# A change to a kernel

A Trainium2 kernel in raw Bass. Each change is traced through the code before it is run; then its result is given, and at the end why.

## The reference

~~~python
import numpy as np
import jax
import jax.numpy as jnp
def _softmax(x, axis=-1):
    return jax.nn.softmax(x, axis=axis)
def _gelu(x):
    return jax.nn.gelu(x, approximate=True)
def _silu(x):
    return jax.nn.silu(x)
def _sigmoid(x):
    return jax.nn.sigmoid(x)
def _layernorm(x, axis=-1, eps=1e-05):
    m = jnp.mean(x, axis=axis, keepdims=True)
    v = jnp.var(x, axis=axis, keepdims=True)
    return (x - m) / jnp.sqrt(v + eps)
def _scatter_add(tgt, idx, src, axis=0):
    return tgt.at[idx].add(src)
def _segment_sum(src, seg, n):
    return jax.ops.segment_sum(src, seg, n)
kernel_name = 'mk_rec_standalone_d1_rec_r8_17ae1a'
def setup_inputs(seed: int=0):
    np.random.seed(seed)
    _w = jnp.asarray
    def _rec_inputs():
        import jax
        import jax.numpy as jnp
        _rk = jax.random.key(seed)
        r_x = -0.000104943 + 0.999951 * jax.random.normal(jax.random.fold_in(_rk, 1), (1024, 24, 1024), jnp.float32)
        return r_x
    r_x = _rec_inputs()
    def _L0_rec_setup():
        import jax, jax.numpy as jnp
        import numpy as np
        B = 1024
        T = 24
        S = 1024
        key = jax.random.key(seed)
        k1, k2, k3, k4, k5 = jax.random.split(key, 5)
        x = jax.random.normal(k1, (B, T, S), dtype=jnp.float32)
        W1 = jax.random.normal(k2, (S, T), dtype=jnp.float32) * (1.0 / np.sqrt(T))
        b1 = jax.random.normal(k3, (S,), dtype=jnp.float32) * 0.01
        W2 = jax.random.normal(k4, (S, S), dtype=jnp.float32) * (1.0 / np.sqrt(S))
        b2 = jax.random.normal(k5, (S,), dtype=jnp.float32) * 0.01
        return {'x': x, 'W1': W1, 'b1': b1, 'W2': W2, 'b2': b2}
    _L0_rec_all = _L0_rec_setup()
    _L0_rec_in = {k: v for k, v in _L0_rec_all.items() if k in ('W1', 'b1', 'W2', 'b2')}
    del _L0_rec_all
    return {'r_x': r_x, 'L0_rec_W1': _L0_rec_in['W1'], 'L0_rec_b1': _L0_rec_in['b1'], 'L0_rec_W2': _L0_rec_in['W2'], 'L0_rec_b2': _L0_rec_in['b2']}
def reference(r_x, L0_rec_W1, L0_rec_b1, L0_rec_W2, L0_rec_b2):
    import jax
    import jax.numpy as jnp
    def _L0_rec_ref(x, W1, b1, W2, b2):
        import jax, jax.numpy as jnp
        import numpy as np
        B = 1024
        T = 24
        S = 1024
        h = jax.nn.sigmoid(jnp.einsum('bts,st->bs', x, W1) + b1)
        return h @ W2.T + b2
    y = _L0_rec_ref(r_x, L0_rec_W1, L0_rec_b1, L0_rec_W2, L0_rec_b2)
    return y
_drawn_inputs = setup_inputs
def setup_inputs(seed=0):
    import zlib
    import numpy as np
    out = dict(_drawn_inputs(seed))
    spreads = {}
    factors = {'L0_rec_b1': 8.0, 'L0_rec_b2': 3.149}
    for name, (base, spread) in spreads.items():
        noise = np.random.default_rng([zlib.crc32(name.encode()), seed]).standard_normal(out[name].shape)
        drawn = base * np.exp(spread * noise) if base else spread * noise
        out[name] = jnp.asarray(drawn.astype(out[name].dtype))
    for name, factor in factors.items():
        out[name] = (out[name] * factor).astype(out[name].dtype)
    return out
~~~

## The kernel

This version passes the check below. Lines that stand in the diff are not repeated here, as marked.

~~~python
from contextlib import ExitStack
import concourse.bass as bass
from concourse import mybir
F32 = mybir.dt.float32
F32R = mybir.dt.float32r
ALU = mybir.AluOpType
# ... lines 7 to 20 stand in the diff
    JT = BANK // P
    SC = S // P
    OH = O // BANK
# ... lines 24 to 57 stand in the diff
    with ExitStack() as ctx:
        def sb(name, shape, dt=F32):
            return ctx.enter_context(nc.sbuf_tensor(name, shape, dt))
        def sem(name):
# ... lines 62 to 68 stand in the diff
        acc = sb("acc", [P, CMAX, BANK])
        h = sb("h", [P, CMAX, BANK])
# ... lines 71 to 77 stand in the diff
        ident = sb("ident", [P, P])
        xbank = [ctx.enter_context(nc.psum_tensor(f"xbank{n}", [P, BANK], F32)) for n in range(XBANKS)]
        pbank = [ctx.enter_context(nc.psum_tensor(f"pbank{n}", [P, BANK], F32)) for n in range(2)]
        x_loaded = [sem(f"x_loaded{n}") for n in range(RING)]
        nat_loaded = [sem(f"nat_loaded{n}") for n in range(NATS)]
        w2_loaded = [sem(f"w2_loaded{n}") for n in range(OH)]
# ... lines 84 to 89 stand in the diff
        set_kept = sem("set_kept")
        w2_turned = sem("w2_turned")
        w_hi_ready = sem("w_hi_ready")
        w_lo_ready = sem("w_lo_ready")
# ... lines 94 to 100 stand in the diff
        tail_hi = sem("tail_hi")
# ... lines 102 to 155 stand in the diff
        @block.tensor
# ... lines 157 to 180 stand in the diff
                if q == 0:
                    pe.wait_ge(b1_loaded, 16)
                    pe.transpose(pbank[0][:, 0:SC], b1row[:, :], ident[0:SC, 0:SC]).then_inc(set_turned, 1)
# ... lines 184 to 189 stand in the diff
                mm.then_inc(set_turned, 1)
            def turn_w2(m):
# ... lines 192 to 229 stand in the diff
                for v in range(len(units[i])):
                    turn_unit(i, v)
                    if i == 0 and v in SETS:
                        turn_set(SETS[v])
                    if i == 0 and v in W2S:
                        turn_w2(W2S[v])
# ... lines 236 to 288 stand in the diff
                    add_unit(i, v)
                    if i == 0 and v - 2 in W2S:
# ... lines 291 to 327 stand in the diff
            def sigmoid(i, c, rows):
# ... lines 329 to 338 stand in the diff
                        nc.scalar.copy(y[:, j, cols], pbank[n % 2][:, :]).then_inc(part_kept, 1)
                if i == 2:
                    for j in range(JT):
                        act.wait_ge(y_added, OH * (j + 1))
# ... lines 343 to 403 stand in the diff
    import concourse.bacc as bacc
    from concourse.bass_utils import run_bass_kernel_spmd as run
    nc = bacc.Bacc("TRN2", target_bir_lowering=False, num_devices=1)
    arrays, args = {}, []
    for name in _INS:
        a = np.ascontiguousarray(inputs[name])
        arrays[f"in_{name}"] = a
        args.append(nc.dram_tensor(f"in_{name}", a.shape, mybir.dt.from_np(a.dtype), kind="ExternalInput").ap())
    rows, cols = inputs["r_x"].shape[0], inputs["L0_rec_W2"].shape[0]
    args.append(nc.dram_tensor("out_y", (rows, cols), F32, kind="ExternalOutput").ap())
    rec_kernel(nc, *args)
    r = run(nc, [arrays], core_ids=[0])
    return r.results[0]["out_y"]
~~~

## The check

Each version is built for the chip and then run in the instruction-level simulator with its race detector on. The run must end, and the outputs must be finite and agree with the reference within bounds. A version can fail by a data race, a semaphore race, a deadlock, NaN or inf, wrong values, a read of memory that it has not written, or a refusal by the build. The simulator fills memory that was never written with NaN and refuses most reads of bytes that still belong to an earlier tile. The race detector takes semaphore waits and drains, with what follows from them, as order. Queue order serves between TensorE's matmuls and transposes, except in the row-tile case below; on another engine it does not order a compute instruction's write after an earlier compute instruction's read, whatever the distance. It also counts as data races, when nothing orders them, two engines on one PSUM bank and 32-partition quadrant, reads included; two matmuls from different row tiles of one tiling mode into one bank and quadrant; and two Pool instructions in which different Q7 cores both read or both write the same 16 partitions, the cores being counted from each operand's start partition. A wait on an engine's compute instruction covers its earlier compute instructions. Most reads of SBUF or PSUM bytes last written under another tensor's name are refused, padding included.

## Change 1, to the kernel above

~~~diff
--- before.py
+++ after.py
@@ -7,14 +7,14 @@
 ACT = mybir.ActivationFunctionType
 P = 128
 BANK = 512
-NK = 4
 STAGES = (
-    (0, 4, 0, 4, (2, 4, 10, 14), "keep"),
-    (0, 4, 4, 4, (0, 3, 10, 14), "last"),
-    (4, 4, 0, 3, (0, 3, 10, 14), "keep"),
-    (4, 4, 3, 3, (0, 3, 10, 14), "add"),
-    (4, 4, 6, 2, (0, 3, 10, 14), "last"),
+    (0, 4, 0, 4, 4, (2, 6, 9, 13, 17), "keep"),
+    (0, 4, 4, 4, 6, (0, 3, 6, 9, 12, 15), "last"),
+    (4, 4, 0, 3, 6, (0, 3, 6, 9, 12, 15), "keep"),
+    (4, 4, 3, 3, 6, (0, 3, 6, 9, 12, 15), "add"),
+    (4, 4, 6, 2, 5, (0, 2, 5, 8), "last"),
 )
+SPLIT = 6
 def rec_kernel(nc, x, W1, b1, W2, b2, out):
     B, T, S = x.shape
     O = W2.shape[0]
@@ -24,34 +24,47 @@
     NS = len(STAGES)
     LAST = NS - 1
     CMAX = 4
-    RING = 6
-    NATS = 2
+    RING = 5
+    NATS = 3
     XBANKS = 6
     assert (B, T, S, O) == (2 * BANK, 24, 1024, 1024)
-    tiles = [s[1] for s in STAGES]
     chunks = [s[3] for s in STAGES]
-    wide = [n * P for n in tiles]
-    fate = [s[5] for s in STAGES]
+    pools = [s[4] for s in STAGES]
+    fate = [s[6] for s in STAGES]
+    NK0, NK = pools[0], max(pools)
+    HALF = JT // 2
     units = []
-    for n in chunks:
-        order = [("x", t, c) for t in range(NK, T - 2) for c in range(n)]
-        order += [("n", 0, c) for c in range(n)]
-        order += [("x", t, c) for t in range(T - 2, T) for c in range(n)]
+    for i in range(NS):
+        order = [("x", t, c, 0, JT) for t in range(pools[i], T - 2) for c in range(chunks[i])]
+        order += [("n", 0, c, 0, JT) for c in range(chunks[i])]
+        order += [("x", t, c, 0, JT) for t in range(T - 2, T) for c in range(chunks[i])]
+        if i == LAST:
+            order = [("x", t, c, 0, JT) for t in range(pools[i], T - SPLIT) for c in range(chunks[i])]
+            order += [("n", 0, c, 0, JT) for c in range(chunks[i])]
+            order += [("x", t, c, 0, HALF) for t in range(T - SPLIT, T) for c in range(chunks[i])]
+            order += [("x", t, c, HALF, HALF) for t in range(T - SPLIT, T) for c in range(chunks[i])]
         units.append(order)
+    HALF_UNITS = SPLIT * chunks[LAST]
     first_unit = [sum(len(o) for o in units[:i]) for i in range(NS)]
-    UNITS = sum(len(o) for o in units)
-    first_h = [sum(chunks[:i]) for i in range(NS)]
-    outs = [OH * n for n in tiles]
-    first_out = [sum(outs[:i]) for i in range(NS)]
-    kept_at = [sum(n for n, f in zip(outs[:i], fate) if f == "keep") for i in range(NS)]
-    added_at = [sum(n for n, f in zip(outs[:i], fate) if f != "keep") for i in range(NS)]
+    groups = [(i, 0, JT) for i in range(LAST)] + [(LAST, 0, HALF), (LAST, HALF, HALF)]
+    first_h = [sum(chunks[i] for i, _, _ in groups[:g]) for g in range(NS + 1)]
+    outs = [OH * nj for _, _, nj in groups]
+    first_out = [sum(outs[:g]) for g in range(NS + 1)]
+    gfate = [fate[i] for i, _, _ in groups]
+    kept_at = [sum(n for n, f in zip(outs[:g], gfate) if f == "keep") for g in range(NS + 1)]
+    added_at = [sum(n for n, f in zip(outs[:g], gfate) if f != "keep") for g in range(NS + 1)]
     item_of, item_end = {}, []
     for i in range(NS):
-        for t in range(NK, T):
-            item_of[i, t] = len(item_end)
-            item_end.append(first_unit[i] + units[i].index(("x", t, chunks[i] - 1)))
-    def chunk_end(i, c):
-        return first_unit[i] + max(v for v, (_, _, cc) in enumerate(units[i]) if cc == c) + 1
+        for v, (kind, t, c, j0, _) in enumerate(units[i]):
+            if kind == "x" and c == chunks[i] - 1:
+                item_of[i, t, j0] = len(item_end)
+                item_end.append(first_unit[i] + v)
+    pool_ts = [(i, k) for i in range(NS) for k in range(pools[i])]
+    first_nat = [sum(pools[:i]) for i in range(NS)]
+    def sum_turned(i):
+        return first_unit[i] + max(v for v, u in enumerate(units[i]) if u[0] == "n") + 1
+    def chunk_end(i, c, j0):
+        return first_unit[i] + max(v for v, u in enumerate(units[i]) if u[2] == c and u[3] <= j0) + 1
     x_v = x.rearrange("(j p) t s -> p j t s", p=P)
     out_v = out.rearrange("(j p) o -> p j o", p=P)
     w2_v = W2.rearrange("(h j p) s -> h p j s", p=P, j=JT)
@@ -62,7 +75,6 @@
             return ctx.enter_context(nc.semaphore(name))
         ring = sb("ring", [P, RING, JT, BANK])
         nat = sb("nat", [P, NATS, JT, BANK])
-        nsum = sb("nsum", [P, JT, BANK])
         w_hi = sb("w_hi", [P, SC, O], F32R)
         w_lo = sb("w_lo", [P, SC, O], F32R)
         y = sb("y", [P, JT, O])
@@ -71,7 +83,8 @@
         h_hi = sb("h_hi", [P, CMAX, BANK], F32R)
         h_lo = sb("h_lo", [P, CMAX, BANK], F32R)
         w1all = sb("w1all", [P, NK, S])
-        b2all = sb("b2all", [P, O])
+        b2x = sb("b2x", [P, O], F32R)
+        ones = sb("ones", [P, P], F32R)
         w1 = sb("w1", [P, SC * T])
         b1row = sb("b1row", [SC, P])
         b1col = sb("b1col", [P, SC])
@@ -84,6 +97,10 @@
         w1_loaded = sem("w1_loaded")
         b1_loaded = sem("b1_loaded")
         b2_loaded = sem("b2_loaded")
+        b2_zeroed = sem("b2_zeroed")
+        b2_rounded = sem("b2_rounded")
+        b2_ready = sem("b2_ready")
+        ones_ready = sem("ones_ready")
         ident_zeroed = sem("ident_zeroed")
         ident_ready = sem("ident_ready")
         set_turned = sem("set_turned")
@@ -94,7 +111,7 @@
         unit_turned = sem("unit_turned")
         unit_added = sem("unit_added")
         nat_weighed = sem("nat_weighed")
-        nat_freed = sem("nat_freed")
+        nat_added = sem("nat_added")
         h_ready = sem("h_ready")
         h_hi_ready = sem("h_hi_ready")
         h_lo_ready = sem("h_lo_ready")
@@ -102,54 +119,64 @@
         tail_lo = sem("tail_lo")
         out_summed = sem("out_summed")
         part_kept = sem("part_kept")
-        b2_added = sem("b2_added")
         y_added = sem("y_added")
         group_stored = sem("group_stored")
         stored = sem("stored")
         block = ctx.enter_context(nc.Block())
-        def out_half(i, n):
+        def out_half(g, n):
             j, oh = divmod(n, OH)
-            return j, (STAGES[i][0] + j) % JT, slice(oh * BANK, (oh + 1) * BANK)
+            return groups[g][1] + j, slice(oh * BANK, (oh + 1) * BANK)
+        def steps_of(g):
+            return 3 * chunks[groups[g][0]] + (gfate[g] == "keep")
         def steps_due(i, v):
-            steps = outs[i - 1] * 3 * chunks[i - 1]
-            lead = 10 * JT // tiles[i]
-            span = (len(units[i]) * 4) // 5 - lead
+            steps = outs[i - 1] * steps_of(i - 1)
+            lead = chunks[i]
+            span = len(units[i]) * 4 // 5 - lead if i < LAST else (len(units[i]) - 2 * HALF_UNITS) * 4 // 5 - lead
             return max(0, min(steps, -(-(v - lead + 1) * steps // span)))
+        def half_due(v):
+            lead = len(units[LAST]) - HALF_UNITS + HALF_UNITS // 2
+            return max(0, v - lead + 1) * 2
         def outs_due(i, v):
-            return steps_due(i, v) // (3 * chunks[i - 1])
-        SETS = {4 + q: q for q in range(1 + NK)}
-        SETS.update({38 + 2 * q: 1 + NK + q for q in range(NK)})
+            return steps_due(i, v) // steps_of(i - 1)
+        EARLY, SETN = 1 + NK0, 1 + 2 * NK
+        SETS = {4 + q: q for q in range(EARLY)}
+        SETS.update({38 + 2 * q: EARLY + q for q in range(SETN - EARLY)})
+        ROWS = [(0, k) for k in range(NK0)] + [(1, k) for k in range(NK)] + [(0, k) for k in range(NK0, NK)]
         W2S = {14 + 3 * m if m < SC else 58 + 3 * (m - SC): m for m in range(OH * SC)}
         @block.sync
         def _(sp):
             sp.dma_start(w1[:, :].rearrange("p (c t) -> p c t", t=T),
                          W1.rearrange("(c p) t -> p c t", p=P)).then_inc(w1_loaded, 16)
             m = 0
-            for i, (j0, nj, c0, n, places, _) in enumerate(STAGES):
+            for i, (j0, _, c0, n, _, places, _) in enumerate(STAGES):
                 cols = slice(c0 * P, (c0 + n) * P)
-                for at in range(T):
-                    before = sum(p < at for p in places)
-                    t = before if at in places else NK + at - before
-                    src = x_v[:, j0:j0 + nj, t, cols]
+                loads = [(t, tj) for kind, t, c, tj, _ in units[i] if kind == "x" and c == 0]
+                for at, (t, tj) in enumerate(loads):
                     if at in places:
-                        if m >= NATS:
-                            sp.wait_ge(nat_freed, m - NATS + 1)
-                        sp.dma_start(nat[:, m % NATS, :nj, :n * P], src).then_inc(nat_loaded[m % NATS], 16)
+                        s, k = pool_ts[m]
+                        if m >= NATS and pool_ts[m - NATS][1] < pools[pool_ts[m - NATS][0]] - 1:
+                            sp.wait_ge(nat_added, m - NATS + 1 - pool_ts[m - NATS][0])
+                        elif m >= NATS:
+                            sp.wait_ge(unit_turned, sum_turned(pool_ts[m - NATS][0]))
+                        sj, sc, sn = STAGES[s][0], STAGES[s][2], STAGES[s][3]
+                        sp.dma_start(nat[:, m % NATS, :, :sn * P],
+                                     x_v[:, sj:sj + JT, k, sc * P:(sc + sn) * P]).then_inc(nat_loaded[m % NATS], 16)
                         m += 1
-                    else:
-                        q = item_of[i, t]
-                        if q >= RING:
-                            sp.wait_ge(unit_turned, item_end[q - RING] + 1)
-                        sp.dma_start(ring[:, q % RING, :nj, :n * P], src).then_inc(x_loaded[q % RING], 16)
+                    q = item_of[i, t, tj]
+                    nj = JT if tj == 0 and (i, t, HALF) not in item_of else HALF
+                    if q >= RING:
+                        sp.wait_ge(unit_turned, item_end[q - RING] + 1)
+                    sp.dma_start(ring[:, q % RING, :nj, :n * P],
+                                 x_v[:, j0 + tj:j0 + tj + nj, t, cols]).then_inc(x_loaded[q % RING], 16)
                     if i == 0 and at == 1:
                         sp.dma_start(y[:, :, :], w2_v[0]).then_inc(w2_loaded[0], 16)
-                    if i == 0 and at == 17:
+                    if i == 0 and at == 13:
                         sp.wait_ge(w2_turned, SC)
                         sp.dma_start(y[:, :, :], w2_v[1]).then_inc(w2_loaded[1], 16)
-            for i in range(2, NS):
-                for n in range(outs[i] if fate[i] == "last" else 0):
-                    _, j, cols = out_half(i, n)
-                    sp.wait_ge(y_added, added_at[i] + n + 1)
+            for g in range(LAST, NS + 1):
+                for n in range(outs[g]):
+                    j, cols = out_half(g, n)
+                    sp.wait_ge(y_added, added_at[g] + n + 1)
                     sp.dma_start(out_v[:, JT + j, cols], y[:, j, cols]).then_inc(stored, 16)
             sp.wait_ge(stored, 16 * OH * JT)
             sp.wait_ge(group_stored, 16 * JT)
@@ -157,24 +184,23 @@
         def _(pe):
             def turn_unit(i, v):
                 u = first_unit[i] + v
-                kind, t, c = units[i][v]
+                kind, t, c, j0, nj = units[i][v]
                 if u >= XBANKS:
                     pe.wait_ge(unit_added, u + 1 - XBANKS)
                 if kind == "x":
-                    q = item_of[i, t]
+                    q = item_of[i, t, j0]
                     if c == 0:
                         pe.wait_ge(x_loaded[q % RING], 16 * (q // RING + 1))
                     tile = ring[:, q % RING, :, c * P:(c + 1) * P]
                 else:
                     if c == 0:
-                        pe.wait_ge(nat_freed, NK * (i + 1))
-                    tile = nsum[:, :, c * P:(c + 1) * P]
-                for j in range(tiles[i]):
+                        pe.wait_ge(nat_added, first_nat[i] + pools[i] - 1 - i)
+                    tile = nat[:, (first_nat[i] + pools[i] - 1) % NATS, :, c * P:(c + 1) * P]
+                for j in range(nj):
                     mm = pe.transpose(xbank[u % XBANKS][:, j * P:(j + 1) * P], tile[:, j, :], ident[:, :])
                 mm.then_inc(unit_turned, 1)
             def turn_set(q):
-                half, k = divmod(q - 1, NK)
-                if q == 1 + NK:
+                if q == EARLY:
                     pe.wait_ge(w_lo_ready, SC)
                 elif q >= 2:
                     pe.wait_ge(set_kept, q - 1)
@@ -184,6 +210,7 @@
                     return
                 if q == 1:
                     pe.wait_ge(w1_loaded, 16)
+                half, k = ROWS[q - 1]
                 for a in range(4):
                     row = w1[:, bass.ds((half * 4 + a) * T + k, 1)].to_broadcast([P, P])
                     mm = pe.transpose(pbank[q % 2][:, a * P:(a + 1) * P], row, ident[:, :])
@@ -192,38 +219,54 @@
                 n, c = divmod(m, SC)
                 if c == 0:
                     pe.wait_ge(w2_loaded[n], 16)
-                    pe.wait_ge(set_kept, (1 + n) * NK + 1)
+                    pe.wait_ge(set_kept, (EARLY, SETN)[n])
                 if m >= 2:
                     pe.wait_ge(w_lo_ready, m - 1)
                 for j in range(JT):
                     mm = pe.transpose(pbank[m % 2][:, j * P:(j + 1) * P], y[:, j, c * P:(c + 1) * P], ident[:, :])
                 mm.then_inc(w2_turned, 1)
-            def product_step(b, k):
-                nch = chunks[b]
-                n, r = divmod(k, 3 * nch)
-                j, _, cols = out_half(b, n)
+            def product_step(g, k):
+                i = groups[g][0]
+                nch, per, bias = chunks[i], steps_of(g), int(gfate[g] == "keep")
+                n, r = divmod(k, per)
+                high = 2 * nch + bias
+                if k < 2 * high:
+                    n, r = divmod(k, high)
+                elif k < 2 * per:
+                    n, r = (k - 2 * high) // nch, high + (k - 2 * high) % nch
+                j, cols = out_half(g, n)
                 if r == 0:
-                    if n == 0:
-                        pe.wait_ge(h_hi_ready, first_h[b] + nch)
-                    if b == 0 and n == 0:
+                    if n == 0 and g < NS:
+                        pe.wait_ge(h_hi_ready, first_h[g] + nch)
+                    elif n == 0:
+                        pe.wait_ge(tail_hi, nch)
+                    if g == 0 and n == 0:
                         pe.wait_ge(w_lo_ready, OH * SC)
-                    if n >= 2 and fate[b] == "keep":
-                        pe.wait_ge(part_kept, kept_at[b] + n - 1)
-                    if n >= 2 and fate[b] != "keep":
-                        pe.wait_ge(y_added, added_at[b] + n - 1)
-                    if n < 2 and b > 0 and fate[b - 1] == "keep":
-                        pe.wait_ge(part_kept, kept_at[b] - 1 + n)
-                    if n < 2 and b > 0 and fate[b - 1] != "keep":
-                        pe.wait_ge(y_added, added_at[b] - 1 + n)
-                if n == 0 and r == 2 * nch:
-                    pe.wait_ge(h_lo_ready, first_h[b] + nch)
-                if r < 2 * nch:
-                    c, a, w = r // 2, h_hi, (w_hi, w_lo)[r % 2]
+                        pe.wait_ge(b2_ready, 1)
+                        pe.wait_ge(ones_ready, 1)
+                    if n >= 2 and gfate[g] == "keep":
+                        pe.wait_ge(part_kept, kept_at[g] + n - 1)
+                    if n >= 2 and gfate[g] != "keep":
+                        pe.wait_ge(y_added, added_at[g] + n - 1)
+                    if n < 2 and g > 0 and gfate[g - 1] == "keep":
+                        pe.wait_ge(part_kept, kept_at[g] - 1 + n)
+                    if n < 2 and g > 0 and gfate[g - 1] != "keep":
+                        pe.wait_ge(y_added, added_at[g] - 1 + n)
+                if n == 0 and r == high and g < NS:
+                    pe.wait_ge(h_lo_ready, first_h[g] + nch)
+                elif n == 0 and r == high:
+                    pe.wait_ge(tail_lo, nch)
+                rows = slice(j * P, (j + 1) * P)
+                if r < bias:
+                    pe.matmul(pbank[n % 2][:, :], ones[:, :], b2x[:, cols], start=True, stop=False)
+                    return
+                if r < high:
+                    c, a, w = (r - bias) // 2, h_hi, (w_hi, w_lo)[(r - bias) % 2]
                 else:
-                    c, a, w = r - 2 * nch, h_lo, w_hi
-                mm = pe.matmul(pbank[n % 2][:, :], a[:, c, j * P:(j + 1) * P], w[:, STAGES[b][2] + c, cols],
-                               start=r == 0, stop=r == 3 * nch - 1)
-                if r == 3 * nch - 1:
+                    c, a, w = r - high, h_lo, w_hi
+                mm = pe.matmul(pbank[n % 2][:, :], a[:, c, rows], w[:, STAGES[i][2] + c, cols],
+                               start=r == 0, stop=r == per - 1)
+                if r == per - 1:
                     mm.then_inc(out_summed, 1)
             pe.wait_ge(ident_ready, 1)
             for i in range(NS):
@@ -236,53 +279,47 @@
                     if i > 0:
                         for k in range(steps_due(i, v - 1) if v else 0, steps_due(i, v)):
                             product_step(i - 1, k)
-            for c in range(chunks[LAST]):
-                for n in range(outs[LAST]):
-                    j, _, cols = out_half(LAST, n)
-                    if c == 0 and n < 2:
-                        pe.wait_ge(y_added, added_at[LAST] - 1 + n)
-                    if c == 0 and n >= 2:
-                        pe.wait_ge(unit_added, UNITS - XBANKS + n - 2 + 1)
-                    if n % OH == 0:
-                        pe.wait_ge(tail_lo, c * tiles[LAST] + j + 1)
-                    bank = pbank[n] if n < 2 else xbank[(UNITS + n - 2) % XBANKS]
-                    for k, (a, w) in enumerate(((h_hi, w_hi), (h_hi, w_lo), (h_lo, w_hi))):
-                        mm = pe.matmul(bank[:, :], a[:, c, j * P:(j + 1) * P], w[:, STAGES[LAST][2] + c, cols],
-                                       start=c == 0 and k == 0, stop=c == chunks[LAST] - 1 and k == 2)
-                    if c == chunks[LAST] - 1:
-                        mm.then_inc(out_summed, 1)
+                    if i == LAST:
+                        for k in range(half_due(v - 1), half_due(v)):
+                            product_step(LAST, k)
+            for k in range(half_due(len(units[LAST]) - 1), outs[LAST] * steps_of(LAST)):
+                product_step(LAST, k)
+            for k in range(outs[NS] * steps_of(NS)):
+                product_step(NS, k)
         @block.vector
         def _(dve):
             def add_unit(i, v):
                 u = first_unit[i] + v
-                kind, t, c = units[i][v]
-                n, rows = chunks[i], slice(0, wide[i])
+                kind, t, c, j0, nj = units[i][v]
+                bank, n = xbank[u % XBANKS][:, :nj * P], chunks[i]
+                total = acc[:, c, j0 * P:(j0 + nj) * P]
                 weight = w1[:, bass.ds((STAGES[i][2] + c) * T + t, 1)]
                 dve.wait_ge(unit_turned, u + 1)
                 if v < n:
                     if i > 0 and c < chunks[i - 1]:
                         dve.wait_ge(h_ready, first_h[i - 1] + c + 1)
-                    nc.vector.tensor_scalar(acc[:, c, rows], xbank[u % XBANKS][:, rows], weight,
-                                            None, ALU.mult).then_inc(unit_added, 1)
+                    nc.vector.tensor_scalar(total, bank, weight, None, ALU.mult).then_inc(unit_added, 1)
                     return
                 dve.wait_ge(unit_added, u - n + 1)
                 if kind == "n":
-                    nc.vector.tensor_tensor(acc[:, c, rows], xbank[u % XBANKS][:, rows], acc[:, c, rows],
-                                            ALU.add).then_inc(unit_added, 1)
+                    nc.vector.tensor_tensor(total, bank, total, ALU.add).then_inc(unit_added, 1)
                 else:
-                    nc.vector.scalar_tensor_tensor(out=acc[:, c, rows], in0=xbank[u % XBANKS][:, rows], scalar=weight,
-                                                   in1=acc[:, c, rows], op0=ALU.mult, op1=ALU.add).then_inc(unit_added, 1)
+                    nc.vector.scalar_tensor_tensor(out=total, in0=bank, scalar=weight, in1=total,
+                                                   op0=ALU.mult, op1=ALU.add).then_inc(unit_added, 1)
             def split_w2(m):
                 n, c = divmod(m, SC)
                 cols = slice(n * BANK, (n + 1) * BANK)
                 dve.wait_ge(w_hi_ready, m + 1)
                 nc.vector.tensor_tensor(w_lo[:, c, cols], pbank[m % 2][:, :], w_hi[:, c, cols].bitcast(F32),
                                         ALU.subtract).then_inc(w_lo_ready, 1)
-            def add_out(b, n, bank):
-                _, j, cols = out_half(b, n)
-                dve.wait_ge(out_summed, first_out[b] + n + 1)
-                dve.wait_ge(b2_added, STAGES[b][0] // JT * JT + j + 1)
-                nc.vector.tensor_tensor(y[:, j, cols], bank[:, :], y[:, j, cols], ALU.add).then_inc(y_added, 1)
+            def add_out(g, n):
+                j, cols = out_half(g, n)
+                dve.wait_ge(out_summed, first_out[g] + n + 1)
+                if g == 1 or g == 3:
+                    dve.wait_ge(part_kept, kept_at[g])
+                if g > 3:
+                    dve.wait_ge(y_added, added_at[3] + OH * j + n % OH + 1)
+                nc.vector.tensor_tensor(y[:, j, cols], pbank[n % 2][:, :], y[:, j, cols], ALU.add).then_inc(y_added, 1)
             dve.wait_ge(w1_loaded, 16)
             for i in range(NS):
                 for v in range(len(units[i])):
@@ -291,37 +328,45 @@
                         split_w2(W2S[v - 2])
                     if i > 0 and fate[i - 1] != "keep" and v >= 2:
                         for n in range(outs_due(i, v - 2), outs_due(i, v - 1)):
-                            add_out(i - 1, n, pbank[n % 2])
+                            add_out(i - 1, n)
+            add_out(LAST, 0)
+            rows = slice(HALF * P, JT * P)
             for c in range(chunks[LAST]):
-                for j in range(tiles[LAST]):
-                    rows = slice(j * P, (j + 1) * P)
-                    dve.wait_ge(h_ready, first_h[LAST] + c * tiles[LAST] + j + 1)
-                    nc.vector.tensor_copy(h_hi[:, c, rows], h[:, c, rows]).then_inc(tail_hi, 1)
-                    dve.wait_ge(tail_hi, c * tiles[LAST] + j + 1)
-                    nc.vector.tensor_tensor(h_lo[:, c, rows], h[:, c, rows], h_hi[:, c, rows].bitcast(F32),
-                                            ALU.subtract).then_inc(tail_lo, 1)
-            for n in range(outs[LAST]):
-                add_out(LAST, n, pbank[n] if n < 2 else xbank[(UNITS + n - 2) % XBANKS])
+                dve.wait_ge(h_ready, first_h[NS] + c + 1)
+                nc.vector.tensor_copy(h_hi[:, c, rows], h[:, c, rows]).then_inc(tail_hi, 1)
+                dve.wait_ge(tail_hi, c + 1)
+                nc.vector.tensor_tensor(h_lo[:, c, rows], h[:, c, rows], h_hi[:, c, rows].bitcast(F32),
+                                        ALU.subtract).then_inc(tail_lo, 1)
+            for n in range(1, outs[LAST]):
+                add_out(LAST, n)
+            for n in range(outs[NS]):
+                add_out(NS, n)
         @block.scalar
         def _(act):
             act.dma_start(b1row[:, :], b1.rearrange("(c p) -> c p", p=P)).then_inc(b1_loaded, 16)
+            for p in (0, 32):
+                act.dma_start(h[p:p + 1, 0:OH, :], b2.rearrange("(a h n) -> a h n", a=1, n=BANK)).then_inc(b2_loaded, 16)
             def keep_set(q):
                 act.wait_ge(set_turned, q + 1)
                 if q == 0:
                     nc.scalar.copy(b1col[:, :], pbank[0][:, 0:SC]).then_inc(set_kept, 1)
                     return
-                half, k = divmod(q - 1, NK)
+                half, k = ROWS[q - 1]
                 nc.scalar.copy(w1all[:, k, half * BANK:(half + 1) * BANK], pbank[q % 2][:, :]).then_inc(set_kept, 1)
             def high_w2(m):
                 n, c = divmod(m, SC)
                 act.wait_ge(w2_turned, m + 1)
                 nc.scalar.copy(w_hi[:, c, n * BANK:(n + 1) * BANK], pbank[m % 2][:, :]).then_inc(w_hi_ready, 1)
-            for q in range(1 + NK):
+            act.wait_ge(b2_loaded, 32)
+            act.wait_ge(b2_zeroed, 1)
+            for p in (0, 32):
+                nc.scalar.copy(b2x[p:p + 1, :].rearrange("a (h n) -> a h n", n=BANK),
+                               h[p:p + 1, 0:OH, :]).then_inc(b2_rounded, 1)
+            for q in range(EARLY):
                 keep_set(q)
-            act.dma_start(b2all[:, :], b2.partition_broadcast(P)).then_inc(b2_loaded, 16)
             for m in range(SC):
                 high_w2(m)
-            for q in range(1 + NK, 1 + 2 * NK):
+            for q in range(EARLY, SETN):
                 keep_set(q)
             for m in range(SC, OH * SC):
                 high_w2(m)
@@ -329,10 +374,11 @@
                 nc.scalar.activation(h[:, c, rows], acc[:, c, rows], ACT.Sigmoid,
                                      bias=b1col[:, bass.ds(STAGES[i][2] + c, 1)]).then_inc(h_ready, 1)
             act.wait_ge(set_kept, 1)
+            act.wait_ge(b2_ready, 1)
             for i in range(NS):
                 if i > 0 and fate[i - 1] == "keep":
                     for n in range(outs[i - 1]):
-                        _, j, cols = out_half(i - 1, n)
+                        j, cols = out_half(i - 1, n)
                         if i > 1 and n == 0:
                             act.wait_ge(group_stored, 16 * JT)
                         act.wait_ge(out_summed, first_out[i - 1] + n + 1)
@@ -343,61 +389,58 @@
                         act.dma_start(out_v[:, j, :], y[:, j, :]).then_inc(group_stored, 16)
                 if i > 0:
                     act.wait_ge(h_lo_ready, first_h[i])
+                rows = slice(0, (JT if i < LAST else HALF) * P)
                 for c in range(chunks[i]):
-                    act.wait_ge(unit_added, chunk_end(i, c))
-                    if i < LAST:
-                        sigmoid(i, c, slice(0, wide[i]))
-                    else:
-                        for j in range(tiles[i]):
-                            sigmoid(i, c, slice(j * P, (j + 1) * P))
-                if i < LAST:
-                    act.wait_ge(out_summed, first_out[i])
-                    for c in range(chunks[i]):
-                        act.wait_ge(h_ready, first_h[i] + c + 1)
-                        nc.scalar.copy(h_hi[:, c, :wide[i]], h[:, c, :wide[i]]).then_inc(h_hi_ready, 1)
+                    act.wait_ge(unit_added, chunk_end(i, c, 0))
+                    sigmoid(i, c, rows)
+                act.wait_ge(out_summed, first_out[i])
+                for c in range(chunks[i]):
+                    act.wait_ge(h_ready, first_h[i] + c + 1)
+                    nc.scalar.copy(h_hi[:, c, rows], h[:, c, rows]).then_inc(h_hi_ready, 1)
+            for c in range(chunks[LAST]):
+                act.wait_ge(unit_added, chunk_end(LAST, c, HALF))
+                sigmoid(LAST, c, slice(HALF * P, JT * P))
         @block.gpsimd
         def _(pool):
             nc.gpsimd.memset(ident[:, :], 0.0).then_inc(ident_zeroed, 1)
             pool.wait_ge(ident_zeroed, 1)
             nc.gpsimd.affine_select(out=ident[:, :], in_=ident[:, :], compare_op=ALU.not_equal, fill=1.0, base=0,
                                     pattern=[[-1, P]], channel_multiplier=1).then_inc(ident_ready, 1)
-            def weighted_sum(i):
-                _, nj, c0, n, _, _ = STAGES[i]
-                ssum = nsum[:, :nj, :n * P]
-                for k in range(NK):
-                    m = i * NK + k
-                    row = w1all[:, k, c0 * P:(c0 + n) * P].unsqueeze(1).to_broadcast([P, nj, n * P])
-                    slot = nat[:, m % NATS, :nj, :n * P]
-                    pool.wait_ge(nat_loaded[m % NATS], 16 * (m // NATS + 1))
-                    if k == 0:
-                        if i == 0:
-                            pool.wait_ge(set_kept, 1 + NK)
-                        else:
-                            pool.wait_ge(unit_turned, first_unit[i] - 2 * chunks[i - 1])
-                        if i == 1:
-                            pool.wait_ge(set_kept, 1 + 2 * NK)
-                        nc.gpsimd.tensor_tensor(ssum, slot, row, ALU.mult).then_inc(nat_freed, 1)
-                    else:
-                        nc.gpsimd.tensor_tensor(slot, slot, row, ALU.mult).then_inc(nat_weighed, 1)
-                        pool.wait_ge(nat_weighed, i * (NK - 1) + k)
-                        pool.wait_ge(nat_freed, m)
-                        nc.gpsimd.tensor_tensor(ssum, ssum, slot, ALU.add).then_inc(nat_freed, 1)
+            nc.gpsimd.memset(b2x[:, :].bitcast(F32), 0.0).then_inc(b2_zeroed, 1)
+            nc.gpsimd.memset(ones[:, :].bitcast(F32), 1.0).then_inc(ones_ready, 1)
+            pool.wait_ge(b2_rounded, 2)
+            low = b2x[32:33, :].rearrange("a (h n) -> a h n", n=BANK)
+            nc.gpsimd.tensor_tensor(low, h[32:33, 0:OH, :], low.bitcast(F32), ALU.subtract).then_inc(b2_ready, 1)
+            def weigh(i, k):
+                _, _, c0, n, _, _, _ = STAGES[i]
+                m = first_nat[i] + k
+                row = w1all[:, k, c0 * P:(c0 + n) * P].unsqueeze(1).to_broadcast([P, JT, n * P])
+                slot = nat[:, m % NATS, :, :n * P]
+                pool.wait_ge(nat_loaded[m % NATS], 16 * (m // NATS + 1))
+                if k == 0 and i < 3:
+                    pool.wait_ge(set_kept, (EARLY, EARLY + NK, SETN)[i])
+                nc.gpsimd.tensor_tensor(slot, slot, row, ALU.mult).then_inc(nat_weighed, 1)
+            def add_sum(i, k):
+                n, m = STAGES[i][3], first_nat[i] + k
+                slot = nat[:, m % NATS, :, :n * P]
+                pool.wait_ge(nat_weighed, m + 1)
+                if k > 1:
+                    pool.wait_ge(nat_added, m - 1 - i)
+                nc.gpsimd.tensor_tensor(slot, slot, nat[:, (m - 1) % NATS, :, :n * P], ALU.add).then_inc(nat_added, 1)
             def low_parts(i):
+                rows = slice(0, (JT if i < LAST else HALF) * P)
                 for c in range(chunks[i]):
                     pool.wait_ge(h_hi_ready, first_h[i] + c + 1)
-                    nc.gpsimd.tensor_tensor(h_lo[:, c, :wide[i]], h[:, c, :wide[i]], h_hi[:, c, :wide[i]].bitcast(F32),
+                    nc.gpsimd.tensor_tensor(h_lo[:, c, rows], h[:, c, rows], h_hi[:, c, rows].bitcast(F32),
                                             ALU.subtract).then_inc(h_lo_ready, 1)
-            def add_b2(b):
-                pool.wait_ge(b2_loaded, 16)
-                for j in range(JT):
-                    pool.wait_ge(part_kept, kept_at[b] + OH * (j + 1))
-                    nc.gpsimd.tensor_tensor(y[:, j, :], y[:, j, :], b2all[:, :], ALU.add).then_inc(b2_added, 1)
             for i in range(NS):
-                weighted_sum(i)
-                if i > 0 and fate[i - 1] == "keep":
-                    add_b2(i - 1)
-                if i < LAST:
-                    low_parts(i)
+                for k in range(pools[i]):
+                    weigh(i, k)
+                    if i > 0 and k == 1:
+                        low_parts(i - 1)
+                    if k > 0:
+                        add_sum(i, k)
+            low_parts(LAST)
 _INS = ["r_x", "L0_rec_W1", "L0_rec_b1", "L0_rec_W2", "L0_rec_b2"]
 def kernel(**inputs):
     import numpy as np
~~~

### Trace

1. Hunks in order.
- Constants: `STAGES` gains pools (4,6,6,6,5) and new `places`; `SPLIT = 6`.
- Setup: RING 5, NATS 3; five-field units; LAST split into halves; `groups`, `pool_ts`, `sum_turned`, `chunk_end`.
- Buffers: `nsum` and `b2all` out; `b2x`, `ones` (F32R) in; `w1all` at NK=6.
- Semaphores: `b2_zeroed`, `b2_rounded`, `b2_ready`, `ones_ready`, `nat_added` in; `nat_freed`, `b2_added` out.
- Helpers: `steps_due`, `half_due`, `SETS`, `ROWS`.
- Sync: `nat` and `ring` loads, stores of groups 4 and 5.
- PE: `turn_unit`, `turn_set`, `product_step` with a bias matmul, tail in `pbank` only.
- DVE: `add_unit`, `add_out`, tail split.
- ACT: `b2` loaded into `h`, copied to `b2x`; sigmoid rows.
- Pool: `b2x`, `ones`, `weigh`, `add_sum`, moved `low_parts`.

2. SBUF bytes per partition. Before: ring 6×8192=49152, nat 16384, nsum 8192, w1all 16384, b2all 4096; sum 94208. After: ring 40960, nat 24576, w1all 24576, b2x 4096, ones 512; sum 94720. Growth is 512. Whole: 94720 + w_hi, w_lo 65536 + y 16384 + acc, h, h_hi, h_lo 32768 + w1 768 + b1row 512 + b1col 32 + ident 512 = 211232. The Trainium skill, SBUF — State Buffer, leaves about 208 KiB after the DMA scratch. Margin about 1,600 bytes.

3. Counts. Units: 21×4=84, 19×4=76, 57, 57, and LAST (13+1+6+6)×2=52. `first_unit` = 0,84,160,217,274. `first_nat` = 0,4,10,16,22; 27 `nat` loads. Places number 5,6,6,6,4 = 27, cumulative 5,11,17,23,27, and all lie below the load counts 20,18,18,18,25. `first_h` = 0,4,8,11,14,16. `outs` = 8,8,8,8,4,4; `first_out` = 0,8,16,24,32,36; `kept_at` = 0,8,8,16,16,16; `added_at` = 0,0,8,8,16,20. Stores: 8 DMAs ×16 = 128 = `16 * OH * JT`.

4. `nat` ring. `nat_added` after `add_sum` at index m of stage i equals m−i (stage 0: m=1..3 gives 1..3; stage 1: m=5 gives 4). Slot m−3 is last read by add m−2, value m−2−i, which is `m - NATS + 1 - pool_ts[..][0]`. m=3 waits 1; m=4 waits 2; m=5 waits 3; m=6 has previous (0,3), the sum, and waits `unit_turned` ≥ 76 (n units v=72..75). m=7, previous (1,0), waits 4. PE waits `first_nat + pools - 1 - i`: 3 for stage 0, 8 for stage 1. `k > 1` waits m−1−i, the previous add. Do two loads share a `nat_loaded` semaphore in flight? The earlier load was consumed by `weigh` before the add that sync waits on.

5. Can sync block on work that needs later loads? m=4 at stage 0 `at`=17 needs `nat_added` 2, which needs `set_kept` ≥ 5 (sets at v=4..8) and loads 0..2, issued at 2, 6, 9. `w2_turned` ≥ 8 at `at`=13 needs v=35, item 8. m=6 at stage 1 `at`=3 needs only stage 0. m=8 at `at`=9 waits `nat_added` 5 = add(1,2), behind `low_parts(0)`, which needs `h_hi_ready` 4, from stage 0 alone. m=11 at `at`=0 of stage 2 waits 8 = add(1,5). m=14 at `at`=9 waits add(2,2), behind `low_parts(1)`, needing `out_summed` ≥ 8, finished in stage 1. m=23 waits add(4,0+1)? Its previous is m=20, (3,4): value 18 = add(3,5), loaded earlier. m=25 at `at`=5 waits 19 = add(4,1)... previous (4,0), 25−2−4=19, behind `low_parts(3)`, needing group 2 finished in stage 3. No cycle.

6. PE waits on `h_lo_ready` for group i−1 during stage i. `low_parts(i-1)` follows weigh(i,1), load m=first_nat+1: stage 1 m=5 at `at`=0; stage 2 m=11 at 0; stage 3 m=17 at 0; stage 4 m=23 at 0. Each precedes that stage's first ring load and depends on earlier stages only.

7. Sets. EARLY=5, SETN=13; late sets at v=38..52, q=5..12; W2S at 14..35 and 58..79. `ROWS` has 12 entries. `set_kept` 11 covers rows (1,0..5) for stage 1 columns 512..1023; 13 adds (0,4),(0,5) for stage 2. q=5 waits `w_lo_ready` 8; q=6 uses pbank0 after `set_kept` 5, and PE already passed the wait of q=5. m=8 waits 13.

8. `b2` path. Two DMAs write `h[0]` and `h[32]` on `b2_loaded`; the single wait is 32, the total. ACT waits `b2_zeroed` before its copies. Pool waits `b2_rounded` ≥ 2; both its inputs start at partition 32. Row 0 holds the rounded value, row 32 the remainder; other rows are zero, so `ones.T @ b2x` is b2. First sigmoid overwrites `h` after `b2_ready` and so after `b2_rounded`. PE waits `b2_ready` and `ones_ready`; the memset of `b2x` precedes both on Pool, and a wait covers earlier instructions. Every byte of `b2x` and `ones` is written under its own name. Neighbours on Pool: `affine_select`, two memsets start at partition 0; the subtract writes partition 32 with core 0, the memset wrote it with core 2, ordered via `b2_zeroed` → ACT → `b2_rounded`. Is a memset through `bitcast(F32)` accepted as producer of an F32R matmul operand? The Trainium skill does not say; this remains open.

9. `product_step` order. Group 0: per=13, high=9. k 0..8 n=0, 9..17 n=1, 18..21 n=0 r=9..12, 22..25 n=1; k=26 gives n=2. Two open groups sit in different banks. `out_summed` order stays n=0,1. `outs_due` reaches 1 at 13 steps while n=0 ends at step 22: DVE may block early on `out_summed`. Stage 2, group 1: steps 96, lead 4, span 41; 12 steps at v=8, add_out(1,0) after add_unit v=9; n=0 ends at k=19, due at v=12; PE needs `unit_added` of v≤6 only. n=1 (24 steps) is consistent. Stage 4, group 3: steps 72, span 20, lead 2; 9 steps at v=4, n=0 ends k=14, due v=5. Closed.

10. Tail. `half_due` lead=46: v=46..51 give k 0..11; group 4 per=6, high=4: k=8 waits `h_lo_ready` 16. The first half ends at v=39 (`chunk_end` 313, 314); `low_parts(LAST)` follows. n=0 ends k=9. DVE add_out(4,0) then the tail split; PE k=12 (n=2) waits `y_added` 17, given. k=18 waits 18, after the split, which needs `h_ready` 17, 18 from sigmoids needing only `unit_added` 325, 326. Does the DVE write of `h_hi` rows 256..511 follow group 3 reads? `out_summed` ≥ 33 in add_out(4,0) covers them. `h_lo` likewise. ACT's second-half write of `h` follows `h_lo_ready` ≥ 14. Group 5 n=0,1 wait `y_added` 19, 20, the last reads of pbank0 and pbank1.

11. `acc` in LAST: v=28 waits `unit_added` u−1 values covering earlier DVE work; v=40 second half likewise. ACT reads columns 0..255 while DVE writes 256..511, disjoint. Ring half items load two rows and PE reads `range(nj)`; 20+18×3+25 items keep their waits.

12. `y`. add_out g=1 waits `part_kept` 8, g=3 waits 16; g>3 waits 8+2j+oh+1, group 3's same piece. Group 3 add_outs all issue: steps complete at v=21. The keep copy at i=1 overwrites W2 in `y` after `out_summed` 1, behind PE's transposes. The bank-free waits of PE use the same counts.

13. No race, cycle or count error was found. Riskiest new access: the sigmoid overwriting `b2` staged in `h`, closed by `act.wait_ge(b2_ready, 1)`. The open risks are build acceptance of the F32R memsets and the thin SBUF margin. The forecast is a pass.

Verdict before the run: it passes the check (chance of passing: 66 in 100).

### Result

The version failed with a data race.

~~~text
RaceCondition: Serialization hazard (Pool instruction with Q7 core 2 writing SBUF partitions 32-47 then Pool instruction with Q7 core 0 writing SBUF partitions 32-47): the earlier instruction is Pool instruction #9 and engine Pool is only synchronized with Pool instructions through #8 when the current instruction issues; two Q7 cores both reading, or both writing, the same 16 SBUF partitions at the same time can corrupt data and hang the Pool engine (seen on trn2 hardware). Make the Pool engine wait for the earlier instruction's completion before it issues the current one.
Earlier instruction:
I-3882 :  PL Memset out=[dt.float32@ones_set:[[128, 128], [1, 128]]] mode=Const constant=1065353216  update:S[ones_ready]++1
Current instruction:
I-3884 :  PL TensorTensor wait:S[b2_rounded]>=2 out=[dt.float32r@b2x_set+32768:[[1024, 1], [1, 1024]]] in=[dt.float32@h_set+65536:[[2048, 1], [1, 1024]], dt.float32@b2x_set+32768:[[1024, 1], [1, 1024]]] op=AluOpType.subtract  update:S[b2_ready]++1
~~~

## Trying a fix

The message sets Pool instruction #9, the `ones` memset, against the subtract into `b2x[32:33]`. The memset starts at partition 0, so core 2 writes partitions 32-47; the subtract starts at 32, so core 0 writes there. Its wait `pool.wait_ge(b2_rounded, 2)` reaches back only through `b2_zeroed`, the memset of `b2x`, which is #8. Placing the `ones` memset after that one and adding the one-partition subtract set off the fault. A Pool wait on `ones_ready` supplies the order and leaves the layout alone. The same slip follows: `weigh(0, 0)` uses partitions 32-47 with core 2 after the subtract, and its waits on `nat_loaded` and `set_kept` 5 do not descend from `b2_ready`, since ACT waits for that only after all `keep_set` calls. A wait on `b2_ready` is needed there.

~~~diff
--- before.py
+++ after.py
@@ -410,6 +410,8 @@
             nc.gpsimd.memset(ones[:, :].bitcast(F32), 1.0).then_inc(ones_ready, 1)
             pool.wait_ge(b2_rounded, 2)
+            pool.wait_ge(ones_ready, 1)
             low = b2x[32:33, :].rearrange("a (h n) -> a h n", n=BANK)
             nc.gpsimd.tensor_tensor(low, h[32:33, 0:OH, :], low.bitcast(F32), ALU.subtract).then_inc(b2_ready, 1)
+            pool.wait_ge(b2_ready, 1)
             def weigh(i, k):
                 _, _, c0, n, _, _, _ = STAGES[i]
~~~

Both Pool transitions between partition starts 0 and 32 now have a completion wait. Each awaited semaphore is raised once by an earlier Pool instruction, and neither producer depends on later Pool work, so no cycle arises. No buffer or count changes. Every later Pool tensor operand starts at partition 0. The remaining risk is a fault elsewhere in the large rewrite that this early race hid, such as a buffer reuse or a numerical error. Chance of passing: 86 in 100.

The patched version passed the check.

The run confirms the reported race is gone and no other fault shows in the check; the patched version was not run on a chip. The patch cures the fault. The `b2_ready` wait was not tested alone. It gives up the subtract's overlap with the start of `weigh(0, 0)`. Another remedy for the reported pair is to place the `ones` memset before the `b2x` memset, so that the existing chain through `b2_zeroed` covers it; the wait on `b2_ready` before `weigh(0, 0)` would still be needed. That order was not run.

## Why change 1 failed

The check's rule decides: two Pool instructions in which different Q7 cores both read or both write the same 16 partitions need a wait or an explicit drain between them, the cores being counted from each operand's start partition. The rule goes by partitions, so it holds although the two instructions write different tensors. The message reports corruption and hangs on trn2. Before the change every Pool operand began at partition 0, so each 16-partition group kept one core throughout.

The trace in hindsight. Step 8 went wrong: "the subtract writes partition 32 with core 0, the memset wrote it with core 2, ordered via `b2_zeroed` → ACT → `b2_rounded`". It saw the core shift, and for the memset of `b2x` the chain does hold. It left the `ones` memset, which it names just before, without a check of its own. It did not test the following `weigh(0, 0)` either.

Step 9 miscounts stage 2: `lead = chunks[i]` is 3 and the span is 42, so 12 steps fall at v=7, `add_out(1, 0)` follows v=8, and k=19 is due at v=11; that suspicion still closes. The remark before it, that DVE may block early, uses group 0's counts, but group 0 is kept and ScalarE copies its outputs; DVE's `add_out` serves no group before group 1.

The open risks of step 13, the F32R memsets and the SBUF margin, did not come true: the patched version keeps both unchanged and passed.

To carry over. When a change adds a Pool instruction whose operand starts at a partition other than 0, check it against every Pool instruction before and after it in which a different core reads, or writes, the same 16 partitions as it does, whatever the tensor. Each such pair needs a wait or an explicit drain that covers the earlier of the two before the later one issues. A semaphore chain covers only the Pool instructions up to the one that increments it.
